# A change to a kernel

A Trainium2 kernel in raw Bass. Each change is traced through the code before it is run; then its result is given, and at the end why.

## The inputs

From the reference program:

~~~python
kernel_name = 'mk_seq_postln_d1_jaxref_r4_feef26'
_drawn_inputs = setup_inputs
def setup_inputs(seed: int=0):
    np.random.seed(seed)
    _w = jnp.asarray
    def _L0_attn_setup():
        import jax, jax.numpy as jnp
        import numpy as np
        B, N, C = (8, 1024, 256)
        key = jax.random.key(seed)
        k1, k2, k3 = jax.random.split(key, 3)
        x = jax.random.normal(k1, (B, N, C), dtype=jnp.float32)
        w_qkv = jax.random.normal(k2, (3 * C, C), dtype=jnp.float32) * C ** (-0.5)
        w_conv1 = jax.random.normal(k3, (C,), dtype=jnp.float32) * C ** (-0.5)
        return {'x': x, 'w_qkv': w_qkv, 'w_conv1': w_conv1}
    _L0_attn_in = _L0_attn_setup()
    def _L0_ffn_setup():
        import jax, jax.numpy as jnp
        import numpy as np
        D = 256
        H = 192
        E = 8
        K = 2
        NS = 2
        ROUTE_SCALE = 1.0
        def _gated_mlp(x, w1, w2):
            h = x @ w1.T
            y, g = jnp.split(h, 2, axis=-1)
            return y * jax.nn.silu(g) @ w2.T
        key = jax.random.key(seed)
        ks = jax.random.split(key, 6)
        s = 0.02
        return {'x': jax.random.normal(ks[0], (2, 256, D), jnp.float32), 'gate_w': jax.random.normal(ks[1], (E, D), jnp.float32) * s, 'W1': jax.random.normal(ks[2], (E, 2 * H, D), jnp.float32) * s, 'W2': jax.random.normal(ks[3], (E, D, H), jnp.float32) * s, 'Ws1': jax.random.normal(ks[4], (2 * NS * H, D), jnp.float32) * s, 'Ws2': jax.random.normal(ks[5], (D, NS * H), jnp.float32) * s}
    _L0_ffn_in = _L0_ffn_setup()
    _d = {'L0_attn_x': _L0_attn_in['x'], 'L0_attn_w_qkv': _L0_attn_in['w_qkv'], 'L0_attn_w_conv1': _L0_attn_in['w_conv1'], 'L0_ffn_gate_w': _L0_ffn_in['gate_w'], 'L0_ffn_W1': _L0_ffn_in['W1'], 'L0_ffn_W2': _L0_ffn_in['W2'], 'L0_ffn_Ws1': _L0_ffn_in['Ws1'], 'L0_ffn_Ws2': _L0_ffn_in['Ws2']}
    _x0 = _d['L0_attn_x']
    _d['L0_attn_x'] = jax.random.normal(jax.random.fold_in(jax.random.key(seed), 1), (2, 2048, 256), dtype=_x0.dtype)
    del _x0
    return _d
def setup_inputs(seed=0):
    import zlib
    import numpy as np
    out = dict(_drawn_inputs(seed))
    spreads = {}
    factors = {'L0_ffn_gate_w': 8.0,
     'L0_ffn_W1': 8.0,
     'L0_ffn_W2': 8.0,
     'L0_ffn_Ws1': 2.875,
     'L0_ffn_Ws2': 2.794}
    for name, (base, spread) in spreads.items():
        noise = np.random.default_rng([zlib.crc32(name.encode()), seed]).standard_normal(out[name].shape)
        drawn = base * np.exp(spread * noise) if base else spread * noise
        out[name] = jnp.asarray(drawn.astype(out[name].dtype))
    for name, factor in factors.items():
        out[name] = (out[name] * factor).astype(out[name].dtype)
    return out
~~~

## The kernel

This version passes the check below. Parts that the changes do not touch are left out, as marked.

~~~python
from contextlib import ExitStack
import numpy as np
import concourse.bass as bass
import concourse.mybir as mybir
F32 = mybir.dt.float32
F32R = mybir.dt.float32r
I32 = mybir.dt.int32
BF16 = mybir.dt.bfloat16
ALU = mybir.AluOpType
ACT = mybir.ActivationFunctionType
AX = mybir.AxisListType
RMAX = bass.bass_isa.ReduceOp.max
RADD = bass.bass_isa.ReduceOp.add
P = 128
B, N, C = 2, 2048, 256
TB = N // P
NT = B * TB
KC = C // P
E, K, H = 8, 2, 192
F = 2 * H
HS = 384
MC = HS // P
G = 4
GT = G * P
NG = NT // G
# ... lines 26 to 28 left out
CAP = B * N + P
BLOCKS = (K * B * N + E * (P - 1)) // P
NBK = -(-BLOCKS // 4) * 4
PAIRS = NBK // 2
IDLE = NBK - K * B * N // P
ROWS = E * CAP + IDLE * P
CX = C + 2 + E
DUMMY = K * B * N
# ... lines 37 to 49 stand in the diff
    with ExitStack() as ctx:
        def sb(name, shape, dt=F32):
            return ctx.enter_context(nc.sbuf_tensor(name, shape, dt))
        def sem(name):
            return ctx.enter_context(nc.semaphore(name))
        def pair(name):
            return [sem(f"{name}_even"), sem(f"{name}_odd")]
        xs = sb("xs", [P, NT, C])
# ... lines 58 to 65 left out
        mix = sb("mix", [P, 4, GT])
        stage = sb("stage", [P, 2, 3072])
        ones = sb("ones", [P, P])
        ident = sb("ident", [P, P])
# ... lines 70 to 109 left out
        weight = sb("weight", [P, 2, 4])
        onesb = sb("onesb", [P, P], BF16)
# ... lines 112 to 129 stand in the diff
        brow = sb("brow", [1, NBK], I32)
        bexpf = sb("bexpf", [P, NBK])
        pack = sb("pack", [1, NBK // 4])
        packed = sb("packed", [1, NBK // 4], I32)
        bank = ctx.enter_context(nc.psum_tensor("bank", [P, 8, 512], F32))
        banks = [bank[:, n] for n in range(8)]
# ... lines 136 to 146 left out
        work = stage[:].rearrange("p h f -> p (h f)")
# ... lines 148 to 150 left out
        at_y = at_prod + 2 * 4 * P
# ... lines 152 to 156 left out
        wvt = work[:, 3 * RING + B * TB * 32:4 * RING].rearrange("p (k c) -> p k c", k=KC)
        agent = padded[:, :, :, 0]
        by = [work[:, at_y + n * 2 * C:at_y + (n + 1) * 2 * C] for n in range(4)]
        xthif, xtlof = (w[:].rearrange("p k t -> p (k t)") for w in (xthi, xtlo))
        hthif, htlof = (w[:].rearrange("p m t -> p (m t)") for w in (hthi, htlo))
        bxhi, bxlo = ([w[:, n * 2 * C:(n + 1) * 2 * C] for n in range(2)] for w in (xthif, xtlof))
# ... lines 163 to 168 stand in the diff
        s_x = [sem(f"x_loaded{n}") for n in range(NG)]
        s_wq, s_wk, s_wv, s_wvt, s_gate = (sem(f"{n}_loaded") for n in ("wq", "wk", "wv", "wv_t", "gate"))
# ... lines 171 to 175 left out
        s_dve, s_pe, s_act = ([sem(f"att{b}_{n}") for b in range(B)] for n in ("vector", "tensor", "scalar"))
# ... lines 177 to 183 left out
        s_pos, s_slot, s_sc = sem("positions"), sem("slots"), pair("scattered")
# ... lines 185 to 187 left out
        s_h, s_sg, s_pr = sem("hidden_psum"), sem("silu"), sem("product")
        s_hhi, s_ht = sem("hidden_hi"), sem("hidden")
# ... lines 190 to 195 stand in the diff
        s_bxp, s_bxhi, s_bx = sem("rows_t_psum"), sem("rows_t_hi"), sem("rows_t")
        s_bh, s_bsg, s_bpr = sem("expert_hidden"), sem("expert_silu"), sem("expert_product")
        s_bhp, s_bhhi, s_bht = sem("expert_ht_psum"), sem("expert_ht_hi"), sem("expert_ht")
        s_by, s_byev = sem("expert_out"), sem("expert_row")
# ... lines 200 to 206 stand in the diff
        s_shift = sem("ln2_shift")
        s_fin, s_out, s_tick = sem("ln2_ready"), sem("out_stored"), sem("wait_taken")
        block = ctx.enter_context(nc.Block())
        DVE = ["g_row", "g", "max", "rcp", "col", "lmax", "mrow", "neg", "prcp", "s_row", "s"]
        PE = ["g", "g_spread", "logits", "col", "r", "lmax_t", "lmax_b", "psum", "s_spread", "value"]
# ... lines 212 to 220 left out
        DOTS = ([("agent", 0, t) for t in range(TB)] + [("agent", 1, t) for t in range(EARLY)]
                + [("logit", 0, t) for t in range(TB)] + [("agent", 1, t) for t in range(EARLY, TB)]
                + [("logit", 1, t) for t in range(TB)])
        def dot_at(kind, b, t):
            return 1 + DOTS.index((kind, b, t))
        token_bank, max_bank, sum_bank = (banks[5], banks[3]), (banks[6], banks[3]), (banks[7], banks[3])
        def hidden(g, m):
            return MC * g + m
        def buf(g, m):
            return hidden(g, m) % 2
        def pairs(step):
            for j in range(PAIRS + 2):
                step(j, lambda d, j=j: j + d if 0 <= j + d < PAIRS else None)
        def parts(s1, s2, a, b, r):
# ... lines 235 to 243 left out
        def _(sp):
# ... lines 245 to 279 left out
            sp.wait_ge(s_mem, 2)
            for n in range(IDLE):
                sp.dma_start(rows_in[E * CAP + n * P:E * CAP + (n + 1) * P, :], clear[:]).then_inc(s_pad, 16)
            def load_rows(j):
                if j >= 4:
                    sp.wait_ge(s_bxp, j - 3)
                    sp.wait_ge(s_to, (j - 4) // 2 + 1)
                for b in (2 * j, 2 * j + 1):
                    r = sp.value_load(brow[0:1, b:b + 1], min_val=0, max_val=ROWS - P)
# ... lines 289 to 295 stand in the diff
            sp.wait_ge(s_ends, 1)
            for e in range(E):
                r = sp.value_load(zrow[0:1, e:e + 1], min_val=0, max_val=ROWS - P)
                sp.dma_start(rows_in[bass.ds(r, P), :], clear[:]).then_inc(s_pad, 16)
            for j in range(4, FULL // 2):
                load_rows(j)
            for n in range(2):
                sp.wait_ge(s_sc[n], 16 * K * G * NP)
            sp.wait_ge(s_pad, 16 * (IDLE + E))
# ... lines 305 to 310 stand in the diff
                             xs[:, t:t + tiles, :]).then_inc(s_out, 16)
            for q in range(NG - 1):
                sp.wait_ge(s_fin, 2 * q + 2)
                store(q * G, G)
            sp.wait_ge(s_fin, 2 * NG - 1)
            store(NT - G, 2)
            sp.wait_ge(s_last, 1)
            store(NT - 2, 2)
            sp.wait_ge(s_out, 16 * (NG + 1))
        @block.gpsimd
        def _(pool):
# ... lines 322 to 330 left out
            pool.memset(clear[:, C:CX], float(OUTS)).then_inc(s_mem, 1)
            pool.wait_ge(s_mem, 2)
            pool.affine_select(out=ident[:], in_=ident[:], compare_op=ALU.not_equal, fill=1.0, base=0,
                               pattern=[[-1, P]], channel_multiplier=1)
            pool.affine_select(out=tri, in_=tri, compare_op=ALU.is_gt, fill=0.0, base=0,
                               pattern=[[1, P]], channel_multiplier=-1).then_inc(s_mem, 1)
            pool.wait_ge(s_mem, 3)
            pool.tensor_copy(trib[:], tri)
# ... lines 339 to 345 stand in the diff
            pool.iota(thr[:], [[P, NT]], base=0, channel_multiplier=0,
                      allow_small_or_imprecise_dtypes=True).then_inc(s_set, 1)
            def low(n):
                pool.wait_ge(s_whi, n + 1)
                pool.tensor_tensor(LO[n], RAW[n], HI[n].bitcast(F32), ALU.subtract).then_inc(s_wlo, 1)
            def token_shift(b):
                pool.wait_ge(s_dot, dot_at("agent", b, TB - 1))
                pool.tensor_tensor(tok2[:, b, :], agent[:, b, :], agent[:, b, :], ALU.subtract).then_inc(s_tsh, 1)
# ... lines 354 to 356 left out
            def rough_rstd(g):
                tiles = slice(g * G, (g + 1) * G)
# ... lines 359 to 390 left out
            results = rows_out[0:DUMMY].rearrange("(k b p j) c -> k b p j c", k=K, b=B, p=P)
            def add_results(q, k):
                if k:
                    pool.wait_ge(s_got[q], 16)
                pool.dma_start(xs[:, q * G:(q + 1) * G, :], results[k, q * G // TB][:, q * G % TB:q * G % TB + G],
                               accum_op=ALU.add).then_inc(s_got[q], 16)
            def rough_rstd2(q):
                tiles = slice(q * G, (q + 1) * G)
                pool.wait_ge(s_var, 2 * q + 2)
# ... lines 400 to 432 stand in the diff
            def high(n):
# ... lines 434 to 448 left out
            def statistics(g):
                tiles = slice(g * G, (g + 1) * G)
                act.wait_ge(s_add, (g + 1) * G)
                act.activation(nmean[:, tiles], rowsum[:, tiles], ACT.Copy, scale=-1.0 / C).then_inc(s_nm, 1)
                act.wait_ge(s_nm, g + 1)
                for t in range(g * G, (g + 1) * G):
                    if t >= 2:
                        act.wait_ge(s_sq, t - 1)
                    act.activation(squares[:, t % 2], xs[:, t, :], ACT.Square, bias=nmean[:, t:t + 1],
                                   accum_out=square[:, t:t + 1]).then_inc(s_sq, 1)
# ... lines 459 to 494 left out
            def block_hi(j):
                act.wait_ge(s_bxp, j + 1)
                act.activation(bxhi[j % 2], bank_x[j % 2], ACT.Copy).then_inc(s_bxhi, 1)
# ... lines 498 to 503 left out
            for g in range(NG):
# ... lines 505 to 507 left out
                if g + 1 < NG:
# ... lines 509 to 512 left out
                if g + 1 < NG:
# ... lines 514 to 519 stand in the diff
                if g == 1:
                    act.wait_ge(s_pe[1], pe_at("value"))
                    act.activation(att[:], banks[3][:, 0:C], ACT.Copy).then_inc(s_row1, 1)
                if g + LN_AHEAD < NG:
                    statistics(g + LN_AHEAD)
            def finish_tiles(q, tiles):
                act.wait_ge(s_shift, q + 1)
                for t in tiles:
                    ins = act.activation(xs[:, t, :], xs[:, t, :], ACT.Identity, bias=ln2[4][:, t:t + 1],
                                         scale=ln2[3][:, t:t + 1])
                ins.then_inc(s_fin, 1)
# ... lines 531 to 537 stand in the diff
                    act.activation(bsg[j % 2], bank_h[j % 2][:, :, H:F], ACT.Silu).then_inc(s_bsg, 1)
                if (j := at(-1)) is not None:
                    act.wait_ge(s_bhp, j + 1)
                    act.activation(bhhi[j % 2].rearrange("p b k t -> p (b k t)"), bank_t, ACT.Copy).then_inc(s_bhhi, 1)
                if (j := at(0)) is not None and j % 2 == 0:
                    act.wait_ge(s_below, j // 2 + 1)
                    act.activation(tanh[:], below[:], ACT.Tanh, scale=0.5).then_inc(s_tanh, 1)
                if (j := at(-2)) is not None:
                    act.wait_ge(s_by, j + 1)
                    if j >= 4:
                        act.wait_ge(s_st[j % 4], 32 * (j // 4))
                    act.wait_ge(s_weight, j // 2 + 1)
                    for b in range(2):
                        at_w = 2 * (j % 2) + b
# ... lines 552 to 579 stand in the diff
            pe.wait_ge(s_a, 1)
            for k in range(KC):
                mm = pe.matmul(banks[0][:, 0:C], first[:, k * P:(k + 1) * P], wq[:, k, :],
                               start=(k == 0), stop=(k == KC - 1))
            mm.then_inc(s_apsum, 1)
            def weighted_sum(bank, b, tiles, kind=None):
                for t in tiles:
# ... lines 587 to 589 left out
                    mm = pe.matmul(bank[q, 0:C], padded[:, b, t, :], xs[:, b * TB + t, :], start=(t < 4),
                                   stop=(t >= TB - 4))
                return mm
            def rows_to_columns(at, rows):
                for k in range(KC):
                    mm = pe.matmul(at[:, k * P:(k + 1) * P], rows[:, k * P:(k + 1) * P], ones[:], start=True, stop=True)
                return mm
            def with_matrix(row, spread, matrix):
                for k in range(KC):
                    mm = pe.matmul(row, spread[:, k * P:(k + 1) * P], matrix[:, k, :], start=(k == 0), stop=(k == KC - 1))
# ... lines 600 to 654 left out
            def logits_of(g):
# ... lines 656 to 658 left out
                for t in range(G):
                    steps = [(xt, k) for xt in (xthi, xtlo) for k in range(KC)]
                    for a, (xt, k) in enumerate(steps):
                        mm = pe.matmul(banks[2][:, t * 2 * E:(t + 1) * 2 * E], xt[:, k, t * P:(t + 1) * P],
# ... lines 663 to 665 left out
            def first_layer(g, m):
# ... lines 667 to 670 left out
                for h, (o, bank) in enumerate (((m * P, banks[4 + 2 * buf(g, m)]), (HS + m * P, banks[5 + 2 * buf(g, m)]))):
# ... lines 672 to 674 left out
                    for a, (w, xt, k) in enumerate(steps):
                        mm = pe.matmul(bank[:], w[:, k, o:o + P], xt[:, k, :],
                                       start=(a == 0), stop=(a == len(steps) - 1))
                mm.then_inc(s_h, 1)
            def places(g):
                pe.wait_ge(s_m, g + 1)
                at = banks[2][:, 64:64 + (G + 1) * E]
                pe.matmul(at, trib[:], chosen[:], start=True, stop=False)
                for d in range(1, G + 1):
                    mm = pe.matmul(at[:, d * E:], onesb[:], chosen[:, 0:(G + 1 - d) * E], start=False, stop=(d == G))
                mm.then_inc(s_pos, 1)
            def second_layer(g, t, chunks):
                bank = banks[4 + 2 * buf(g, 1) + t // 2]
                for m in chunks:
                    steps = [(hthi, ws2hi), (htlo, ws2hi), (hthi, ws2lo)]
                    for a, (ht, w) in enumerate(steps):
                        mm = pe.matmul(bank[:, (t % 2) * C:(t % 2 + 1) * C], ht[:, m, t * P:(t + 1) * P],
# ... lines 692 to 697 stand in the diff
                if g == 1:
                    token_sums(1)
                first_layer(g, 1)
# ... lines 701 to 706 stand in the diff
                pe.wait_ge(s_ht, hidden(g, 0) + 1)
# ... lines 708 to 710 left out
                if g + 1 < NG:
# ... lines 712 to 717 stand in the diff
                for t in range(G):
# ... lines 719 to 730 left out
            def block_transposes(j):
                pe.wait_ge(s_ld[j % 4], 32 * (j // 4 + 1))
                for b in range(2):
                    for k in range(KC):
                        mm = pe.transpose(bank_x[j % 2][:, (2 * b + k) * P:(2 * b + k + 1) * P],
                                          xq[j // 2 % 2][:, (2 * j + b) % 4, k * P:(k + 1) * P], ident[:])
                mm.then_inc(s_bxp, 1)
            transposes(0)
            for g in range(NG):
                group(g)
# ... lines 741 to 747 stand in the diff
                        if 2 * j == FULL:
                            pe.wait_ge(s_pack, 2)
                        load_experts(j // 2)
                    if j == 1:
                        for u in range(2):
                            pe.wait_ge(s_zev[u], NG)
                    pe.wait_ge(s_bx, j + 1)
                    steps = [(bx, w, k) for bx, w in ((bxhi, w1hi), (bxlo, w1hi), (bxhi, w1lo)) for k in range(KC)]
                    for b in range(2):
                        e = ids[2 * j + b]
                        for a, (bx, w, k) in enumerate(steps):
                            mm = pe.matmul(bank_h[j % 2][:, b, 0:F], bx[j % 2][:, (2 * b + k) * P:(2 * b + k + 1) * P],
                                           w[:, bass.ds(e, 1), k, :], start=(a == 0), stop=(a == len(steps) - 1))
                    mm.then_inc(s_bh, 1)
                if (j := at(-1)) is not None:
# ... lines 763 to 765 left out
                    for b in range(2):
                        for k in range(2):
                            mm = pe.transpose(bank_t[:, (2 * b + k) * P:(2 * b + k + 1) * P],
                                              bprod[j % 2][:, b, k * P:(k + 1) * P], ident[:])
                    mm.then_inc(s_bhp, 1)
                if (j := at(-2)) is not None:
# ... lines 772 to 774 left out
                    for b in range(2):
# ... lines 776 to 779 left out
                        for a, (ht, w) in enumerate(steps):
                            mm = pe.matmul(bank_y[:, b * C:(b + 1) * C], ht, w[:, bass.ds(e, 1), :],
# ... lines 782 to 785 left out
        def _(vec):
# ... lines 787 to 900 left out
            def rows_lo(g):
                for k in range(KC):
                    vec.wait_ge(s_xhi, KC * g + k + 1)
                    ins = vec.tensor_tensor(xtlo[:, k, :], banks[k][:], xthi[:, k, :].bitcast(F32), ALU.subtract)
                ins.then_inc(s_xt, 1)
            def route(g):
# ... lines 907 to 922 left out
                for k in range(K):
                    ins = vec.tensor_tensor(sel[:, k], eota[:].unsqueeze(1).broadcast_to([P, G, E]),
# ... lines 925 to 930 left out
            def slots(g):
# ... lines 932 to 935 left out
                for k in range(K):
                    ins = vec.tensor_tensor(sel[:, k], sel[:, k], slotf[:], ALU.mult)
# ... lines 938 to 940 left out
                for k in range(K):
                    with nc.allow_low_precision(reason="row numbers below 2**24: exact"):
                        ins = vec.tensor_reduce(slot[:, g * G:(g + 1) * G, k:k + 1], sel[:, k], AX.X, ALU.add)
                ins.then_inc(s_slot, 1)
            steps = [0]
            def table(ins):
                steps[0] += 1
# ... lines 948 to 966 stand in the diff
                for k in (2, 1):
                    table(vec.scalar_tensor_tensor(pack[:, quads], pack[:, quads], float(E), near[k], ALU.mult, ALU.add))
                vec.scalar_tensor_tensor(packed[:, quads], pack[:, quads], float(E), near[0], ALU.mult,
                                         ALU.add).then_inc(s_pack, 1)
            def full_blocks():
# ... lines 972 to 1022 stand in the diff
                                  ALU.mult).then_inc(s_pr, 1)
            def hidden_lo(g, m):
                vec.wait_ge(s_hhi, hidden(g, m) + 1)
                vec.tensor_tensor(htlo[:, m, :], prod[buf(g, m)], hthi[:, m, :].bitcast(F32),
                                  ALU.subtract).then_inc(s_ht, 1)
            def add_routed_input(g, u):
                bank = banks[4 + 2 * buf(g, 1) + u]
                vec.wait_ge(s_z[u], g + 1)
                vec.tensor_tensor(xs[:, g * G + 2 * u:g * G + 2 * u + 2, :], bank[:].rearrange("p (t c) -> p t c", t=2),
                                  x2[g % 2][:, 2 * u:2 * u + 2, 0:C], ALU.add).then_inc(s_zev[u], 1)
            def block_lo(j):
                vec.wait_ge(s_bxhi, j + 1)
                vec.tensor_tensor(bxlo[j % 2], bank_x[j % 2], bxhi[j % 2].bitcast(F32), ALU.subtract).then_inc(s_bx, 1)
            def group(g):
# ... lines 1037 to 1063 left out
                if g + 1 < NG:
                    rows_lo(g + 1)
                if g == 0:
                    token_max(1)
# ... lines 1068 to 1084 stand in the diff
            for g in range(NG):
                group(g)
            def destinations(q):
                quad = slice(4 * q, 4 * q + 4)
                rows = xq[q % 2]
                same = second[:, q % 2].unsqueeze(2)
                vec.tensor_tensor(same, rows[:, :, C + 1:C + 2], bexpf[:, quad].unsqueeze(2),
                                  ALU.is_equal).then_inc(s_same, 1)
                vec.tensor_tensor(below[:], rows[:, :, C + 2:CX], rows[:, :, C + 2:C + 3].broadcast_to([P, 4, E]),
                                  ALU.subtract).then_inc(s_below, 1)
# ... lines 1095 to 1099 left out
            def weights(q):
# ... lines 1101 to 1106 left out
                vec.scalar_tensor_tensor(exp, tanh[:], 1.0, low, ALU.add, ALU.mult).then_inc(s_soft[2], 1)
                vec.wait_ge(s_soft[2], q + 1)
                vec.tensor_reduce(share[:, 0], exp, AX.X, ALU.add).then_inc(s_soft[3], 1)
                vec.scalar_tensor_tensor(second[:, q % 2], exp[:, :, 1], -1.0, second[:, q % 2], ALU.add,
                                         ALU.mult).then_inc(s_soft[4], 1)
                vec.wait_ge(s_soft[3], q + 1)
                vec.reciprocal(share[:, 1], share[:, 0]).then_inc(s_soft[5], 1)
                vec.wait_ge(s_soft[5], q + 1)
                vec.scalar_tensor_tensor(weight[:, q % 2], second[:, q % 2], 1.0, share[:, 1], ALU.add,
# ... lines 1116 to 1122 stand in the diff
                    vec.wait_ge(s_bsg, j + 1)
                    vec.tensor_tensor(bprod[j % 2][:, :, 0:H], bank_h[j % 2][:, :, 0:H], bsg[j % 2], ALU.mult).then_inc(s_bpr, 1)
                    if j % 2:
                        weights(j // 2)
                if (j := at(-1)) is not None:
                    split = bank_t.rearrange("p (b k t) -> p b k t", b=2, k=2)
                    vec.wait_ge(s_bhhi, j + 1)
# ... lines 1130 to 1147 stand in the diff
                vec.wait_ge(s_bst, 2 * q + h + 1)
                for t in (2 * h, 2 * h + 1):
                    ins = vec.bn_aggr(mv[:, q * G + t, :], bst[:, t, :])
                ins.then_inc(s_var, 1)
            def scale_and_shift(q):
                tiles = slice(q * G, (q + 1) * G)
                mean, var = mv[:, tiles, 0], mv[:, tiles, 1]
                std, rough, work, fine, shift = (a[:, tiles] for a in ln2)
                if q < HIDDEN:
                    vec.wait_ge(s_rough, q + 1)
                else:
                    vec.wait_ge(s_std, q + 1 - HIDDEN)
                    vec.reciprocal(rough, std).then_inc(s_n[0], 1)
                    vec.wait_ge(s_n[0], q + 1 - HIDDEN)
                vec.tensor_tensor(work, rough, rough, ALU.mult).then_inc(s_n[1], 1)
                vec.wait_ge(s_n[1], q + 1)
                vec.scalar_tensor_tensor(work, var, EPS, work, ALU.add, ALU.mult).then_inc(s_n[2], 1)
                vec.wait_ge(s_n[2], q + 1)
                vec.tensor_scalar(work, work, -0.5, 1.5, ALU.mult, ALU.add).then_inc(s_n[3], 1)
                vec.wait_ge(s_n[3], q + 1)
                vec.tensor_tensor(fine, rough, work, ALU.mult).then_inc(s_n[4], 1)
                vec.wait_ge(s_n[4], q + 1)
                vec.scalar_tensor_tensor(shift, mean, -1.0, fine, ALU.mult, ALU.mult).then_inc(s_shift, 1)
            def both(q):
# ... lines 1172 to 1188 stand in the diff
            ins.then_inc(s_last, 1)
def kernel(**inputs):
# ... lines 1191 to 1211 left out
~~~

## The check

Each version is built for the chip and then run in the instruction-level simulator with its race detector on. The run must end, and the outputs must be finite and agree with the reference within bounds. A version can fail by a data race, a semaphore race, a deadlock, NaN or inf, wrong values, a read of memory that it has not written, or a refusal by the build. The simulator fills memory that was never written with NaN and refuses most reads of bytes that still belong to an earlier tile.

## Change 1, to the kernel above

~~~diff
--- before.py
+++ after.py
@@ -37,13 +37,14 @@
 OUTS = DUMMY + NBK * P
 HR = H - P
 RING = 1536
-FULL = 24
-FULL_AFTER = 4
-CLOSED = 5
-CLOSED_PAIRS = -(-((K * CLOSED * GT + E * (P - 1)) // P) // 2)
-HIDDEN = 3
-COMBINE = CLOSED_PAIRS + 7
+FULL = 16
+FULL_AFTER = 3
+PHASES = NG - FULL_AFTER + 1
+SEGS = PHASES * E
+HIDDEN = 4
 assert FULL * P <= K * FULL_AFTER * GT - E * (P - 1) and FULL % 4 == 0
+def closed_pairs(groups):
+    return -(-((K * groups * GT + E * (P - 1)) // P) // 2)
 def post_norm_layer(nc, x, w_qkv, w_kv_t, w_conv, gate_t, w1_t, w2_t, ws1_t, ws2_t, out):
     rows_in = nc.dram_tensor("rows_in", [ROWS, CX], F32, kind="Internal").ap()
     rows_out = nc.dram_tensor("rows_out", [OUTS, C], F32, kind="Internal").ap()
@@ -112,18 +113,20 @@
         trib = sb("trib", [P, P], BF16)
         ln2t = sb("ln2t", [P, 5, NT])
         ebase = sb("ebase", [P, E])
-        jota = sb("jota", [P, NBK])
         thr = sb("thr", [P, NT])
-        te = sb("te", [P, 2, NBK])
-        tc = sb("tc", [P, 6, E])
+        tc = sb("tc", [P, 4, E])
         taken = sb("taken", [P, E])
-        closed = sb("closed", [P, E])
-        ends = sb("ends", [P, 2, E])
-        lens = sb("lens", [P, 2, E])
-        upto = sb("upto", [P, 2, E])
-        unit = sb("unit", [P, 2 * E])
-        base = sb("base", [P, 2 * E + 1])
-        jump = sb("jump", [P, 2 * E])
+        ends = sb("ends", [P, PHASES, E])
+        lens = sb("lens", [P, PHASES, E])
+        upto = sb("upto", [P, SEGS])
+        unit = sb("unit", [P, SEGS])
+        turn = sb("turn", [P, PHASES, E])
+        base = sb("base", [P, SEGS + 1])
+        jump = sb("jump", [P, SEGS])
+        passed = sb("passed", [P, 2, SEGS])
+        entry = sb("entry", [P, 3])
+        jcol = sb("jcol", [P, 1])
+        eblock = sb("eblock", [P, E])
         clear = sb("clear", [P, CX])
         eota = sb("eota", [P, E])
         zrow = sb("zrow", [1, E], I32)
@@ -163,6 +166,7 @@
         bhhi = [hthif[:, n * 4 * P:(n + 1) * 4 * P].rearrange("p (b k t) -> p b k t", b=2, k=2) for n in range(2)]
         bhlo = [htlof[:, n * 2 * P:(n + 1) * 2 * P].rearrange("p (b t) -> p b t", b=2) for n in range(2)]
         ln2 = [ln2t[:, n] for n in range(5)]
+        last_results = mix[:].rearrange("p n t -> p (n t)").rearrange("p (k j c) -> p k j c", k=K, c=C)
         tokf = tok[:].rearrange("p b t -> p (b t)")
         bank_x, bank_h = banks[0:2], [bank[:, 2 + 2 * n:4 + 2 * n] for n in range(2)]
         bank_t, bank_y = banks[6], banks[7]
@@ -190,6 +194,7 @@
         s_z = [sem(f"shared_psum{u}") for u in range(2)]
         s_zev = [sem(f"shared_added{u}") for u in range(2)]
         s_tb, s_tbl, s_pack = sem("table_steps"), sem("block_table"), sem("experts_packed")
+        s_entry, s_table = sem("block_entries"), sem("table_psum")
         s_ends = sem("ends_of_regions")
         s_same, s_row, s_to = sem("second_choices"), sem("block_rows"), sem("block_places")
         s_ld = [sem(f"rows_loaded{n}") for n in range(4)]
@@ -200,7 +205,8 @@
         s_st = [sem(f"rows_stored{n}") for n in range(4)]
         s_below, s_tanh, s_weight = sem("logits_below"), sem("tanh"), sem("row_weights")
         s_soft = [sem(f"row_{n}") for n in ("denominators", "reciprocals", "exps", "sums", "shares", "seconds")]
-        s_got = [sem(f"results_added{q}") for q in range(NG)]
+        s_got = [sem(f"results_added{q}") for q in range(NG - 1)]
+        s_last_in, s_last_sum, s_last_x = [sem(f"last_results{h}") for h in range(2)], sem("last_summed"), sem("last_added")
         s_bst, s_var, s_std = sem("ln2_sums"), sem("ln2_stats"), sem("ln2_std")
         s_vare, s_rough, s_last = sem("ln2_var_eps"), sem("ln2_rough"), sem("last_tiles_ready")
         s_n = [sem(f"ln2_newton{n}") for n in range(5)]
@@ -289,7 +295,7 @@
                     sp.dma_start(xq[j // 2 % 2][:, b % 4], rows_in[bass.ds(r, P), :]).then_inc(s_ld[j % 4], 16)
             sp.wait_ge(s_wlo, PIECES)
             for n in range(2):
-                sp.wait_ge(s_sc[n], 16 * K * G * (FULL_AFTER // 2))
+                sp.wait_ge(s_sc[n], 16 * K * G * ((FULL_AFTER + 1 - n) // 2))
             sp.wait_ge(s_tbl, 1)
             for j in range(4):
                 load_rows(j)
@@ -305,6 +311,13 @@
             sp.wait_ge(s_tbl, 2)
             for j in range(FULL // 2, PAIRS):
                 load_rows(j)
+            for n in range(4):
+                sp.wait_ge(s_st[n], 32 * (PAIRS // 4))
+            results = rows_out[0:DUMMY].rearrange("(k b p j) c -> k b p j c", k=K, b=B, p=P)
+            for h in range(2):
+                for k in range(K):
+                    sp.dma_start(last_results[:, k, 2 * h:2 * h + 2],
+                                 results[k, B - 1][:, TB - G + 2 * h:TB - G + 2 * h + 2]).then_inc(s_last_in[h], 16)
             def store(t, tiles):
                 b, j = t // TB, t % TB
                 sp.dma_start(out[b].rearrange("(p j) c -> p j c", j=TB)[:, j:j + tiles, :],
@@ -339,7 +352,8 @@
             pool.iota(begin[:], [[CAP, E]], base=0, channel_multiplier=0, allow_small_or_imprecise_dtypes=True)
             pool.iota(ebase[:], [[CAP, E]], base=0, channel_multiplier=0, allow_small_or_imprecise_dtypes=True)
             pool.iota(eota[:], [[1, E]], base=0, channel_multiplier=0, allow_small_or_imprecise_dtypes=True)
-            pool.iota(jota[:], [[1, NBK]], base=0, channel_multiplier=0, allow_small_or_imprecise_dtypes=True)
+            pool.iota(eblock[:], [[CAP // P, E]], base=0, channel_multiplier=0, allow_small_or_imprecise_dtypes=True)
+            pool.iota(jcol[:], [[0, 1]], base=0, channel_multiplier=1, allow_small_or_imprecise_dtypes=True)
             pool.iota(token[:], [[N, B], [1, TB]], base=0, channel_multiplier=TB,
                       allow_small_or_imprecise_dtypes=True)
             pool.iota(spare[:], [[P, NBK]], base=DUMMY, channel_multiplier=1, allow_small_or_imprecise_dtypes=True)
@@ -400,33 +414,25 @@
                 pool.tensor_scalar(ln2[0][:, tiles], mv[:, tiles, 1], EPS, None, ALU.add).then_inc(s_vare, 1)
                 pool.wait_ge(s_vare, q + 1)
                 pool.tensor_tensor(ln2[1][:, tiles], ln2[0][:, tiles], half[:], ALU.pow).then_inc(s_rough, 1)
-            ADDS = [(0, 0), (1, 0), (0, 1)]
-            for q in range(2, CLOSED):
-                ADDS += [(q, 0), (q - 1, 1)]
-            ADDS += [(CLOSED - 1, 1)]
+            ADDS = {16: (0, 0), 17: (1, 0), 18: (0, 1), 20: (2, 0), 21: (1, 1), 22: (3, 0), 24: (2, 1), 25: (4, 0), 27: (3, 1),
+                    28: (5, 0), 30: (4, 1), 31: (5, 1), 32: (6, 0), 34: (6, 1)}
             for j in range(PAIRS):
                 if j % 2 == 0:
                     pool.wait_ge(s_to, j // 2 + 1)
-                if (q := j - COMBINE) % 2 == 0 and 0 <= q // 2 < HIDDEN:
-                    rough_rstd2(q // 2)
+                if (q := j - 23) % 3 == 0 and 0 <= q // 3 < HIDDEN:
+                    rough_rstd2(q // 3)
                 pool.wait_ge(s_byev, j + 1)
                 for b in range(2):
                     pool.indirect_dma_start(
                         rows_out[:, :], bass.IndirectOffsetOnAxis(place[:, 2 * j + b:2 * j + b + 1], 0),
                         by[j % 4][:, b * C:(b + 1) * C], None).then_inc(s_st[j % 4], 16)
-                if j == CLOSED_PAIRS:
-                    for n in range(4):
-                        pool.wait_ge(s_st[n], 32 * (CLOSED_PAIRS // 4))
-                    for u in range(2):
-                        pool.wait_ge(s_zev[u], CLOSED)
-                if 0 <= j - CLOSED_PAIRS < len(ADDS):
-                    add_results(*ADDS[j - CLOSED_PAIRS])
-            for n in range(4):
-                pool.wait_ge(s_st[n], 32 * (PAIRS // 4))
-            for u in range(2):
-                pool.wait_ge(s_zev[u], NG)
-            for k in range(K):
-                for q in range(CLOSED, NG):
+                if j in ADDS:
+                    q, k = ADDS[j]
+                    if k == 0:
+                        for n in range(4):
+                            pool.wait_ge(s_st[n], 32 * (closed_pairs(max(q + 1, FULL_AFTER)) // 4))
+                        for u in range(2):
+                            pool.wait_ge(s_zev[u], q + 1)
                     add_results(q, k)
         @block.scalar
         def _(act):
@@ -514,6 +520,7 @@
                     rows_hi(g + 1)
                 else:
                     block_hi(0)
+                    block_hi(1)
                 if g == 0:
                     value_exp(1)
                     act.preload_act_table(ACT.Silu)
@@ -531,7 +538,7 @@
             def halves(q, h):
                 return range(q * G + 2 * h, q * G + 2 * h + 2)
             def step(i, at):
-                if (j := at(1)) is not None:
+                if (j := at(1)) is not None and j > 1:
                     block_hi(j)
                 if (j := at(0)) is not None:
                     act.wait_ge(s_bh, j + 1)
@@ -552,28 +559,20 @@
                         ins = act.activation(by[j % 4][:, b * C:(b + 1) * C], bank_y[:, b * C:(b + 1) * C], ACT.Copy,
                                              scale=weight[:, j // 2 % 2, at_w:at_w + 1])
                     ins.then_inc(s_byev, 1)
-                if 0 <= (n := i - COMBINE - 4) < 2 * HIDDEN:
-                    finish_tiles(n // 2, halves(n // 2, n % 2))
+                if (n := i - 27) % 3 < 2 and 0 <= n // 3 < HIDDEN:
+                    finish_tiles(n // 3, halves(n // 3, n % 3))
             pairs(step)
-            for n in range(PAIRS + 2 - COMBINE - 4, 2 * HIDDEN):
-                finish_tiles(n // 2, halves(n // 2, n % 2))
             act.preload_act_table(ACT.Sqrt)
             def deviations(q):
                 tiles = slice(q * G, (q + 1) * G)
                 act.wait_ge(s_var, 2 * q + 2)
                 act.activation(ln2[0][:, tiles], mv[:, tiles, 1], ACT.Sqrt, bias=epst[:]).then_inc(s_std, 1)
-            for q in range(HIDDEN, CLOSED):
+            for q in range(HIDDEN, NG):
                 deviations(q)
-            for q in range(HIDDEN, CLOSED):
-                finish_tiles(q, halves(q, 0))
-                finish_tiles(q, halves(q, 1))
-            deviations(CLOSED)
-            for q in range(CLOSED, NG):
-                if q + 1 < NG:
-                    deviations(q + 1)
-                finish_tiles(q, halves(q, 0))
-                if q + 1 < NG:
-                    finish_tiles(q, halves(q, 1))
+                if q > HIDDEN:
+                    for h in range(2):
+                        finish_tiles(q - 1, halves(q - 1, h))
+            finish_tiles(NG - 1, halves(NG - 1, 0))
         @block.tensor
         def _(pe):
             pe.wait_ge(s_wq, 32)
@@ -692,6 +691,12 @@
                                        w[:, m, :], start=(t % 2 == 0 and m == 0 and a == 0),
                                        stop=(m == MC - 1 and a == len(steps) - 1), skip_group_check=True)
                 return mm
+            def spread_table(n):
+                pe.wait_ge(s_entry, n + 1)
+                for k in range(2):
+                    mm = pe.matmul(banks[2 + k][:, F:F + P], entry[:, k:k + 1].broadcast_to([P, P]), ident[:], start=True,
+                                   stop=True, skip_group_check=True)
+                mm.then_inc(s_table, 1)
             def group(g):
                 logits_of(g)
                 first_layer(g, 0)
@@ -701,6 +706,8 @@
                 places(g)
                 if g == 1:
                     spread_token_sums(1, banks[3][:, C:2 * C])
+                if g == FULL_AFTER + 1:
+                    spread_table(0)
                 first_layer(g, 2)
                 if g == 1:
                     value(1, banks[3][:, 0:C])
@@ -712,6 +719,7 @@
                     transposes(g + 1)
                 else:
                     block_transposes(0)
+                    block_transposes(1)
                     pe.wait_ge(s_pack, 1)
                     load_experts(0)
                 pe.wait_ge(s_ht, hidden(g, 1) + 1)
@@ -741,7 +749,9 @@
             pe.wait_ge(s_wlo, PIECES)
             pe.wait_ge(s_slot, NG)
             def step(i, at):
-                if (j := at(1)) is not None:
+                if i == 1:
+                    spread_table(1)
+                if (j := at(1)) is not None and j > 1:
                     block_transposes(j)
                 if (j := at(0)) is not None:
                     if j % 2 == 0 and j:
@@ -948,19 +958,25 @@
                 ins.then_inc(s_tb, 1)
                 vec.wait_ge(s_tb, steps[0])
             count, blocks, last, first_of = (tc[:, n, :] for n in range(4))
-            flat_ends, flat_lens, flat_upto = (a[:].rearrange("p h e -> p (h e)") for a in (ends, lens, upto))
-            bid, start = te[:, 0, :], te[:, 1, :]
-            early = work[:, at_y:at_y + 4 * 2 * C]
-            late = mix[:].rearrange("p n t -> p (n t)")
-            REST = NBK - FULL
-            def grid_of(space, blocks, parts):
-                return space[:, 0:blocks * parts].rearrange("p (j s) -> p j s", s=parts)
-            def blocks_of(dst, space, compare, lowest):
-                over = space[:, 0:E * (NT - lowest)].rearrange("p (e t) -> p e t", e=E)
+            over = work[:, at_y:at_y + E * NT].rearrange("p (e t) -> p e t", e=E)
+            def counts():
                 table(vec.tensor_tensor(count, begin[:], ebase[:], ALU.subtract))
-                table(vec.tensor_tensor(over, thr[:, lowest:NT].unsqueeze(1).broadcast_to([P, E, NT - lowest]),
+            def blocks_of(dst, compare, lowest):
+                table(vec.tensor_tensor(over[:, :, lowest:], thr[:, lowest:NT].unsqueeze(1).broadcast_to([P, E, NT - lowest]),
                                         count.unsqueeze(2).broadcast_to([P, E, NT - lowest]), compare))
-                table(vec.tensor_reduce(dst, over, AX.X, ALU.add))
+                table(vec.tensor_reduce(dst, over[:, :, lowest:], AX.X, ALU.add))
+            def entries(segs, upto, first_row):
+                vec.scalar_tensor_tensor(passed[:, 0, 0:segs], upto, jcol[:], turn[:].rearrange("p h e -> p (h e)")[:, 0:segs],
+                                         ALU.is_le, ALU.mult, entry[:, 0:1])
+                table(vec.scalar_tensor_tensor(passed[:, 1, 0:segs], upto, jcol[:], jump[:, 0:segs], ALU.is_le, ALU.mult,
+                                               entry[:, 2:3]))
+                vec.scalar_tensor_tensor(entry[:, 1:2], jcol[:], first_row, entry[:, 2:3], ALU.add,
+                                         ALU.add).then_inc(s_entry, 1)
+            def rows_of(n, at):
+                vec.wait_ge(s_table, n + 1)
+                vec.tensor_scalar(brow[:, at], banks[3][0:1, F + at.start:F + at.stop], float(P), None,
+                                  ALU.mult).then_inc(s_tbl, 1)
+                table(vec.tensor_copy(bexpf[:, at], banks[2][:, F + at.start:F + at.stop]))
             def pack_experts(quads):
                 near = [bexpf[0:1, :].rearrange("o (q f) -> o q f", f=4)[:, quads, f] for f in range(4)]
                 table(vec.tensor_copy(pack[:, quads], near[3]))
@@ -972,51 +988,32 @@
                 vec.wait_ge(s_slot, FULL_AFTER)
                 vec.wait_ge(s_wlo, PIECES)
                 vec.memset(unit[:], 1.0)
-                blocks_of(blocks, early, ALU.is_le, 1)
+                table(vec.memset(turn[:], 1.0))
+                vec.memset(turn[:, :, E - 1], 1.0 - E)
+                counts()
+                blocks_of(ends[:, 0], ALU.is_lt, 0)
+                blocks_of(blocks, ALU.is_le, 1)
                 table(vec.tensor_tensor_scan(last, unit[:, 0:E], blocks, 0.0, ALU.mult, ALU.add))
                 table(vec.tensor_tensor(first_of, last, blocks, ALU.subtract))
             def full_rows():
-                grid = grid_of(early, FULL, E - 1)
-                at, rows = slice(0, FULL), base[:, 0:E]
-                table(vec.scalar_tensor_tensor(rows, first_of, float(-P), ebase[:], ALU.mult, ALU.add))
+                table(vec.tensor_tensor(base[:, 0:E], eblock[:], first_of, ALU.subtract))
                 table(vec.tensor_tensor(jump[:, 0:E - 1], base[:, 1:E], base[:, 0:E - 1], ALU.subtract))
-                table(vec.tensor_tensor(grid, jota[:, at].unsqueeze(2).broadcast_to([P, FULL, E - 1]),
-                                        last[:, 0:E - 1].unsqueeze(1).broadcast_to([P, FULL, E - 1]), ALU.is_ge))
-                table(vec.tensor_reduce(bexpf[:, at], grid, AX.X, ALU.add))
-                table(vec.tensor_tensor(grid, grid, jump[:, 0:E - 1].unsqueeze(1).broadcast_to([P, FULL, E - 1]), ALU.mult))
-                table(vec.tensor_reduce(start[:, at], grid, AX.X, ALU.add))
-                vec.scalar_tensor_tensor(brow[:, at], jota[0:1, at], float(P), start[0:1, at], ALU.mult,
-                                         ALU.add).then_inc(s_tbl, 1)
-                table(vec.tensor_scalar(last, last, float(FULL), None, ALU.min))
-                table(vec.scalar_tensor_tensor(taken[:], first_of, float(FULL), last, ALU.min, ALU.subtract))
-            def rest_counts():
-                blocks_of(ends[:, 1], late, ALU.is_lt, 0)
-                vec.tensor_copy(ends[:, 0], closed[:])
-                vec.tensor_tensor(lens[:, 0], closed[:], taken[:], ALU.add)
-                table(vec.tensor_tensor(lens[:, 1], ends[:, 1], closed[:], ALU.subtract))
-                table(vec.tensor_tensor_scan(flat_upto, unit[:], flat_lens, float(FULL), ALU.mult, ALU.add))
-                vec.tensor_scalar(base[:, 2 * E:2 * E + 1], flat_upto[:, 2 * E - 1:2 * E], float(-P), float(E * CAP),
-                                  ALU.mult, ALU.add)
-                table(vec.tensor_tensor(flat_ends, flat_ends, flat_upto, ALU.subtract))
-                table(vec.scalar_tensor_tensor(base[:, 0:2 * E].rearrange("p (h e) -> p h e", h=2), ends[:], float(P),
-                                               ebase[:].unsqueeze(1).broadcast_to([P, 2, E]), ALU.mult, ALU.add))
-                table(vec.tensor_tensor(jump[:], base[:, 1:2 * E + 1], base[:, 0:2 * E], ALU.subtract))
-            def rest_grid():
-                table(vec.tensor_tensor(grid_of(late, REST, 2 * E),
-                                        jota[:, FULL:NBK].unsqueeze(2).broadcast_to([P, REST, 2 * E]),
-                                        flat_upto.unsqueeze(1).broadcast_to([P, REST, 2 * E]), ALU.is_ge))
-                table(vec.tensor_reduce(bid[:, FULL:NBK], grid_of(late, REST, 2 * E), AX.X, ALU.add))
-            def rest_jumps():
-                grid = grid_of(late, REST, 2 * E)
-                table(vec.tensor_tensor(grid, grid, jump[:].unsqueeze(1).broadcast_to([P, REST, 2 * E]), ALU.mult))
-                table(vec.tensor_reduce(start[:, FULL:NBK], grid, AX.X, ALU.add))
+                entries(E - 1, last[:, 0:E - 1], base[:, 0:1])
+                table(vec.tensor_scalar(taken[:], last, float(FULL), None, ALU.min))
+                table(vec.scalar_tensor_tensor(taken[:], first_of, float(FULL), taken[:], ALU.min, ALU.subtract))
             def rest_rows():
-                at = slice(FULL, NBK)
-                table(vec.scalar_tensor_tensor(start[0:1, at], jota[0:1, at], float(P), start[0:1, at], ALU.mult, ALU.add))
-                vec.tensor_scalar(brow[:, at], start[0:1, at], base[0:1, 0:1], None, ALU.add).then_inc(s_tbl, 1)
-                table(vec.tensor_scalar(bexpf[:, at], bid[:, at], float(E), float(-E), ALU.is_ge, ALU.mult))
-                table(vec.scalar_tensor_tensor(bexpf[:, at], bid[:, at], float(2 * E - 1), bexpf[:, at], ALU.min, ALU.add))
-                pack_experts(slice(FULL // 4, NBK // 4))
+                counts()
+                blocks_of(ends[:, PHASES - 1], ALU.is_lt, 0)
+                vec.tensor_tensor(lens[:, 0], ends[:, 0], taken[:], ALU.add)
+                table(vec.tensor_tensor(lens[:, 1:PHASES], ends[:, 1:PHASES], ends[:, 0:PHASES - 1], ALU.subtract))
+                table(vec.tensor_tensor_scan(upto[:], unit[:], lens[:].rearrange("p h e -> p (h e)"), float(FULL), ALU.mult,
+                                             ALU.add))
+                vec.tensor_scalar(base[:, SEGS:SEGS + 1], upto[:, SEGS - 1:SEGS], -1.0, float(E * CAP // P), ALU.mult, ALU.add)
+                table(vec.tensor_tensor(lens[:], ends[:], upto[:].rearrange("p (h e) -> p h e", e=E), ALU.subtract))
+                table(vec.tensor_tensor(base[:, 0:SEGS].rearrange("p (h e) -> p h e", e=E), lens[:],
+                                        eblock[:].unsqueeze(1).broadcast_to([P, PHASES, E]), ALU.add))
+                table(vec.tensor_tensor(jump[:], base[:, 1:SEGS + 1], base[:, 0:SEGS], ALU.subtract))
+                entries(SEGS, upto[:], base[:, 0:1])
             def product(g, m):
                 vec.wait_ge(s_sg, hidden(g, m) + 1)
                 vec.tensor_tensor(prod[buf(g, m)], banks[4 + 2 * buf(g, m)][:], sg[buf(g, m)],
@@ -1068,17 +1065,21 @@
                     token_shift(1)
                 if g + 1 == FULL_AFTER:
                     full_blocks()
+                elif FULL_AFTER <= g < NG - 1:
+                    vec.wait_ge(s_slot, g + 1)
+                    counts()
+                    blocks_of(ends[:, g + 1 - FULL_AFTER], ALU.is_lt, 0)
                 if g == FULL_AFTER:
                     full_rows()
-                if g + 1 == CLOSED:
-                    blocks_of(closed[:], early, ALU.is_lt, 0)
-                if g == CLOSED:
+                if g == FULL_AFTER + 1:
+                    rows_of(0, slice(0, FULL))
                     pack_experts(slice(0, FULL // 4))
                     for n in range(2):
                         vec.memset(bprod[n][:, :, H:2 * P], 0.0)
                 if g + 1 == NG:
                     block_lo(0)
-                    rest_counts()
+                    block_lo(1)
+                    rest_rows()
                 for u in range(2):
                     add_routed_input(g, u)
             rows_lo(0)
@@ -1116,7 +1117,8 @@
                                          ALU.mult).then_inc(s_weight, 1)
             def step(i, at):
                 if (j := at(1)) is not None:
-                    block_lo(j)
+                    if j > 1:
+                        block_lo(j)
                     if j % 2:
                         destinations(j // 2)
                 if (j := at(0)) is not None:
@@ -1130,18 +1132,26 @@
                     vec.tensor_tensor(bhlo[j % 2], split[:, :, 0], bhhi[j % 2][:, :, 0].bitcast(F32), ALU.subtract)
                     vec.tensor_tensor(bhhi[j % 2][HR:P, :, 1], split[0:HR, :, 1], bhhi[j % 2][0:HR, :, 1].bitcast(F32),
                                       ALU.subtract).then_inc(s_bht, 1)
-                if i == 0:
-                    rest_grid()
-                if i == 1:
-                    rest_jumps()
                 if i == 2:
-                    rest_rows()
-                if 0 <= (n := i - COMBINE) < 2 * HIDDEN:
-                    statistics(n // 2, n % 2)
-                if (n := i - COMBINE - 3) % 2 == 0 and 0 <= n // 2 < HIDDEN:
-                    scale_and_shift(n // 2)
+                    rows_of(1, slice(FULL, NBK))
+                if i == 3:
+                    pack_experts(slice(FULL // 4, NBK // 4))
+                if (n := i - 23) % 3 < 2 and 0 <= n // 3 <= HIDDEN:
+                    statistics(n // 3, n % 3)
+                if (n := i - 26) % 3 == 0 and 0 <= n // 3 < HIDDEN:
+                    scale_and_shift(n // 3)
             def statistics(q, h):
-                vec.wait_ge(s_got[q], 16 * K)
+                if q < NG - 1:
+                    vec.wait_ge(s_got[q], 16 * K)
+                else:
+                    tiles = slice(q * G + 2 * h, q * G + 2 * h + 2)
+                    vec.wait_ge(s_last_in[h], 16 * K)
+                    vec.tensor_tensor(last_results[:, 0, 2 * h:2 * h + 2], last_results[:, 0, 2 * h:2 * h + 2],
+                                      last_results[:, 1, 2 * h:2 * h + 2], ALU.add).then_inc(s_last_sum, 1)
+                    vec.wait_ge(s_last_sum, h + 1)
+                    vec.tensor_tensor(xs[:, tiles, :], xs[:, tiles, :], last_results[:, 0, 2 * h:2 * h + 2],
+                                      ALU.add).then_inc(s_last_x, 1)
+                    vec.wait_ge(s_last_x, h + 1)
                 for t in (2 * h, 2 * h + 1):
                     ins = vec.bn_stats(bst[:, t, :], xs[:, q * G + t, :])
                 ins.then_inc(s_bst, 1)
@@ -1172,17 +1182,10 @@
                 statistics(q, 0)
                 statistics(q, 1)
             pairs(step)
-            for n in range((PAIRS + 1 - COMBINE - 3) // 2 + 1, HIDDEN):
-                scale_and_shift(n)
-            for q in range(HIDDEN, CLOSED):
+            for q in range(HIDDEN + 1, NG):
                 both(q)
-            for q in range(HIDDEN, CLOSED):
-                scale_and_shift(q)
-            both(CLOSED)
-            for q in range(CLOSED, NG):
-                if q + 1 < NG:
-                    both(q + 1)
-                scale_and_shift(q)
+                scale_and_shift(q - 1)
+            scale_and_shift(NG - 1)
             vec.wait_ge(s_shift, NG)
             for t in range(NT - 2, NT):
                 ins = vec.tensor_scalar(xs[:, t, :], xs[:, t, :], ln2[3][:, t:t + 1], ln2[4][:, t:t + 1], ALU.mult, ALU.add)
~~~

### Trace

1. Hunks in order. Constants: NT 32, NG 8, PAIRS 36, NBK 72.
- `FULL` 16, `FULL_AFTER` 3, `PHASES` 6, `SEGS` 48, `HIDDEN` 4, `closed_pairs`.
- SBUF: `jota`, `te`, `closed` go. `turn`, `passed`, `entry`, `jcol`, `eblock` come. `ends` and `lens` become [P,6,8].
- `last_results`: a [P,2,4,256] view of `mix`.
- New semaphores `s_entry`, `s_table`, `s_last_in`, `s_last_sum`, `s_last_x`. `s_got` has 7 entries.
- SP: new `s_sc[n]` threshold; four loads into `last_results`.
- Pool: iotas into `eblock` and `jcol`; `ADDS` table; per-group waits on `s_st` and `s_zev`.
- ACT: `block_hi(1)` moves early; new `finish_tiles` and `deviations` order.
- PE: `spread_table` into `banks[2+k][:, 384:512]`; `block_transposes(1)` moves early.
- DVE: `counts`, `blocks_of`, `entries`, `rows_of`, `rest_rows`; `block_lo(1)` moves early; new tail.

2. The assert: 16·128 = 2048 ≤ 2·3·512 − 8·127 = 2056, so it holds. Scatter waits: n=0 gives 2 groups (0 and 2), n=1 gives 1 group (1). Groups 0 to 2 are covered.

3. Pool waits, `32 * (closed_pairs(max(q + 1, FULL_AFTER)) // 4)`. `closed_pairs(g)` is 16, 20, 24, 28, 32 for g = 3 to 7. Each value is a multiple of 4.
- q=0 at j=16 waits for 128 on each `s_st[n]`. Pair 16's stores are already issued on `s_st[0]`. Could their increments stand in for pair 12's? Pool waited on `s_byev` 17, and ACT gave that only after `act.wait_ge(s_st[j % 4], 32 * (j // 4))`, which is 128. The threshold was already met before pair 16 was issued.
- q=2 at j=20 waits for 128. q=3 at j=22 waits for 160, with pairs 20 to 22 in flight. `s_st[3]` has only pairs up to 19 issued, so its count is exact. The other three were passed through ACT.
- q=4 at j=25 waits for 192, q=5 at j=28 for 224, q=6 at j=32 for 256. The same chain orders each.
- SP's final wait is 32·9 = 288, the full count.

4. Deadlock on the hidden layer norm.
- Pool `rough_rstd2(0)` at j=23 waits for `s_var` 2, before storing pair 23. DVE runs `statistics(0,0)` at i=23 and `(0,1)` at i=24. The lines that call `bn_aggr` are left out.
- DVE step 24 needs PE's `s_bh` 25, so `load_rows(24)` and (25). Those wait on `s_bxp` and `s_to`, not on Pool stores.
- ACT step 24 writes `by` for pair 22, waiting for `s_st[2]` 160 (pair 18), which is issued. ACT first needs pair 23 at step 29, so no cycle forms.
- `s_got[q]` is waited at i = 23, 26, 29, 32, 35. The second adds are issued at j = 18, 21, 24, 27, 30, five steps earlier, and Pool at j needs only ACT step j+2.
- `scale_and_shift` runs at i = 26, 29, 32, 35. `finish_tiles` runs at 27/28 through 36/37, and i reaches 37. `s_fin` is 8 after the loop, 14 after group 6, and 15 at the end, matching `2 * NG - 1`.
- Tail: `both(5)` needs `s_got[5]` (j=31). `scale_and_shift(4)` waits for `s_std` 1 from `deviations(4)`, whose `s_var` 10 came in the loop. The chain alternates without a cycle.

5. `last_results` in `mix`. The SP writes follow `s_st` 288, which lies downstream of all expert work. The old table use of `mix` is gone. DVE waits for `s_last_in[h]` 32, both DMAs of that half, then chains through `s_last_sum` and `s_last_x`. The removed `s_zev` wait for group 7 is replaced by DVE's own earlier `add_routed_input(7,u)`, with many waited steps between.

6. `spread_table(0)` and bank 2.
- It is issued in PE `group(4)` after `places(4)`, which writes `banks[2][:, 64:104]` and increments `s_pos`. `slots(4)` then feeds `s_slot`; its wait and its read of those positions sit in lines 932 to 935, left out.
- The only gate printed is `pe.wait_ge(s_entry, n + 1)`. `entries` runs in `full_rows()` at `g == FULL_AFTER`, in DVE group 3. So `s_entry` = 1 was reached a whole group earlier and orders nothing in group 4.
- PE therefore issues the matmul into `banks[2][:, 384:512]` directly behind `places(4)`. The positions in bank 2 have no other use than being read after `s_pos`, and that reader is released at the same moment.
- The Trainium skill, PSUM, says two engines on one bank and quadrant collide even at disjoint columns, and that guarding must go by bank, not by address. Both accesses span all 128 partitions.
- No printed wait holds `spread_table(0)` until `s_slot` 5. The passing code has such a guard before its next phase: `pe.wait_ge(s_slot, NG)`. The diff's context shows `first_layer(g, 2)` next, with no wait between.
- The conflict stands as an unordered PE write against a DVE read of bank 2. `start=True` clears only bits, so the position data survives.

7. `rows_of(0)` runs at the end of DVE group 4 and reads banks 2 and 3 after `s_table` 1. PE's `logits_of(5)` writes bank 2. It needs `xtlo` from `rows_lo(5)`, which DVE issues before `rows_of(0)`. The waits at 656 to 658 are left out. The last increments after the read are `s_zev`, and no printed PE wait on them precedes `logits_of(5)`. This is a second possible bank 2 conflict.

8. `spread_table(1)` runs at PE step 1. `bank_h[0]` is banks 2 and 3.
- PE step 0 wrote `bank_h[0][:, b, 0:384]` and incremented `s_bh` to 1. ACT then reads `[:, :, H:F]` for Silu, and DVE reads `[:, :, 0:H]`.
- `s_entry` 2 comes from `rest_rows()` in DVE group 7, before any step. PE writes banks 2 and 3 immediately after `s_bh` 1, while ACT's Silu reads them. Nothing orders the two.
- `rows_of(1)` at DVE i=2 reads them after the product of pair 2, while PE is on `bank_h[1]`. PE's pair 4 at step 4 depends on `block_lo(4)` at DVE i=3, which comes later, so that part looks ordered.

9. Same-engine neighbours.
- `table(vec.memset(turn[:], 1.0))` precedes the column memset. Several table waits follow before `entries` reads `turn`.
- The accumulator `entry[:, 2:3]` is waited before its read.
- `ends[:, 0..5]` are written at g = 2, 3, 4, 5, 6 and in `rest_rows`, so all are written.
- The stride-0 `broadcast_to` stationary operand is a free-dimension step. Whether the builder accepts it, the Trainium skill does not say.
- `over` aliases `by`, whose first write comes only in the pair steps.

10. Weighing. Counts, thresholds and the tail are consistent, and no deadlock was found. Steps 6 and 8 show PE writes into banks 2 and 3, gated only by a semaphore that does not follow another engine's reads of the same bank. Step 6 comes first in time, and step 8 rests wholly on printed lines. The columns are disjoint, so only a bank-level check catches these. A PSUM bank conflict is the expected first failure.

Verdict before the run: it fails with a data race (chance of passing: 30 in 100).

### Result

The version failed with a data race.

~~~text
PsumBankConflict: PSUM bank conflict (core 0): DVE READ(bank) and the earlier PE WRITE(bank) both use PSUM bank 2, partitions 0-31, and nothing orders them: the earlier instruction is PE instruction #554 and engine DVE is only synchronized with PE instructions through #553.
Prior Instruction I-3419 :  PE Matmult wait:S[block_entries]>=1 out=[dt.float32@bank_set+1408:[[4096, 128], [1, 128]]] in=[dt.float32@ident_set:[[128, 128], [1, 128]], dt.float32@entry_set:[[3, 128], [0, 128]]] start_tensor_calc=True stop_tensor_calc=True tile_size=(128, 128) tile_position=(0, 0) 
Current Instruction I-8163 : DVE TensorTensor wait:S[positions]>=5 out=[dt.float32@slotf_set:[[32, 128], [1, 32]]] in=[dt.float32@bank_set+1088:[[4096, 128], [1, 32]], dt.float32@begin_set:[[8, 128], [0, 4], [1, 8]]] op=AluOpType.add  update:S[route_places]++1
~~~

## Trying a fix

Step 6 found it: matmul #554 (I-3419), gated by `block_entries` >= 1, is `spread_table(0)`; I-8163 is the bank 2 read in `slots(4)`, `positions` >= 5. The patch also orders the bank uses of steps 7 and 8, including DVE's table reads.

~~~diff
--- before.py
+++ after.py
@@ -699,4 +699,6 @@
                 mm.then_inc(s_table, 1)
             def group(g):
+                if g == FULL_AFTER + 2:
+                    pe.wait_ge(s_tbl, 1)
                 logits_of(g)
                 first_layer(g, 0)
@@ -707,6 +709,4 @@
                 if g == 1:
                     spread_token_sums(1, banks[3][:, C:2 * C])
-                if g == FULL_AFTER + 1:
-                    spread_table(0)
                 first_layer(g, 2)
                 if g == 1:
@@ -718,4 +718,7 @@
                 if g + 1 < NG:
                     transposes(g + 1)
+                    if g == FULL_AFTER + 1:
+                        pe.wait_ge(s_slot, g + 1)
+                        spread_table(0)
                 else:
                     block_transposes(0)
@@ -751,4 +754,5 @@
             def step(i, at):
                 if i == 1:
+                    pe.wait_ge(s_bpr, 1)
                     spread_table(1)
                 if (j := at(1)) is not None and j > 1:
@@ -975,7 +979,7 @@
             def rows_of(n, at):
                 vec.wait_ge(s_table, n + 1)
+                table(vec.tensor_copy(bexpf[:, at], banks[2][:, F + at.start:F + at.stop]))
                 vec.tensor_scalar(brow[:, at], banks[3][0:1, F + at.start:F + at.stop], float(P), None,
                                   ALU.mult).then_inc(s_tbl, 1)
-                table(vec.tensor_copy(bexpf[:, at], banks[2][:, F + at.start:F + at.stop]))
             def pack_experts(quads):
                 near = [bexpf[0:1, :].rearrange("o (q f) -> o q f", f=4)[:, quads, f] for f in range(4)]
~~~

`s_slot` 5 follows the position read; the move after `transposes(5)` lets DVE reach `slots(4)` first. `s_tbl` 1 now follows both table reads and gates `logits_of(5)`. `s_bpr` 1 follows ACT's and DVE's reads of pair 0. None of these waits appears circular. Left-out reads or another hidden fault in the new schedule remain the main risk. Chance of passing: 72 in 100.

The patched version passed the check.

The patched version passed, though it was not run on a chip. It cures the reported pair: `pe.wait_ge(s_slot, g + 1)` holds the matmul until the position read is over. The `s_tbl` and `s_bpr` waits were not tested alone, so the pass does not prove either one needed. PE gives up overlap with `slots(4)`, `rows_of(0)` and the first `bprod` product. `s_slot` comes only after the reductions of `slots(4)`; an increment given by the last bank 2 read in `slots(4)` would be enough to guard bank 2.

## Why change 1 failed

The rule is the Trainium skill's, PSUM: two engines on one bank and quadrant collide even at disjoint columns. On a chip an overlap raises `PSUM_COLLISION` and the reader mostly gets wrong data, here the scatter positions.

Before the change no table matmul wrote bank 2 between `places(g)` and the position read. For group 4 the next printed PE write there was in `logits_of(5)`. Its operand `xtlo` comes from `rows_lo(5)`, which DVE issues after `slots(4)`; the PE wait itself likely sits in the left-out lines 656 to 658.

The trace in hindsight. Step 6 decided it and named the reported pair. The reader's lines were left out, so the DVE read was inferred from `s_pos`; the message confirms it.

Step 4 is false in saying that the lines that call `bn_aggr` are left out: they are printed as the tail of `statistics(q, h)`, behind `vec.wait_ge(s_bst, 2 * q + h + 1)`, and end in `ins.then_inc(s_var, 1)`.

Steps 7 and 8 were not put to the test: the failing run stopped at step 6's pair, and the patched version has waits for both. Step 7 rested on left-out lines; the patched version orders that pair by `s_tbl`, which is now incremented after both table reads. Step 8 rested on printed lines, and `s_bpr` 1 now orders it, since the product waits for `s_bsg` and so follows ACT's read too. Step 9's doubt is settled: the build accepted the stride-0 operand.

To carry over. When a change adds a matmul into spare columns of a PSUM bank already in use, list the other engines' accesses to that bank around its place in PE order. For each access on the same quadrants, find the wait that puts it before the matmul or the wait that puts it after. A wait ahead of the matmul in PE order that an increment given before the access already meets does neither.
